# A change to a kernel

A Trainium2 kernel in raw Bass. Each change is traced through the code before it is run; then its result is given, and at the end why.

## The inputs

From the reference program:

~~~python
kernel_name = 'mk_flamingo_gated_d4_seqx_r8_b2e90d'
~~~

The reference program's inputs, by name, type and shape:

~~~text
x: float32 [8, 128, 128]
ctx_1024: float32 [8, 77, 128]
g_xattn: float32 [4]
g_ffn: float32 [4]
L0_xattn_W: float32 [128, 128]
L0_xattn_b: float32 [128]
L0_ffn_clip_x: float32 [1]
L0_ffn_clip_down: float32 [1]
L0_ffn_w_gate: float32 [352, 128]
L0_ffn_w_up: float32 [352, 128]
L0_ffn_w_down: float32 [128, 352]
L1_xattn_Wq: float32 [128, 128]
L1_xattn_bq: float32 [128]
L1_xattn_Wk: float32 [128, 128]
L1_xattn_bk: float32 [128]
L1_xattn_Wv: float32 [128, 128]
L1_xattn_bv: float32 [128]
L1_xattn_Wo: float32 [128, 128]
L1_xattn_bo: float32 [128]
L1_ffn_w_gate: float32 [512, 128]
L1_ffn_w_up: float32 [512, 128]
L1_ffn_w_down: float32 [128, 512]
L2_xattn_w_sim: float32 [384]
L2_xattn_b_sim: float32 [1]
L2_xattn_W_qv: float32 [512, 128]
L2_xattn_b_qv: float32 [128]
L2_ffn_w_gate: float32 [352, 128]
L2_ffn_w_up: float32 [352, 128]
L2_ffn_w_down: float32 [128, 352]
L3_xattn_w_q: float32 [128, 128]
L3_xattn_w_k: float32 [128, 128]
L3_xattn_w_v: float32 [128, 128]
L3_xattn_w_o: float32 [128, 128]
L3_ffn_W_in: float32 [128, 512]
L3_ffn_b_in: float32 [512]
L3_ffn_W_out: float32 [512, 128]
L3_ffn_b_out: float32 [128]
~~~

## The kernel

This version passes the check below. Parts that the changes do not touch are left out, as marked.

~~~python
from contextlib import ExitStack
import concourse.bass as bass
from concourse import mybir
F32 = mybir.dt.float32
BF16 = mybir.dt.bfloat16
ALU = mybir.AluOpType
ACT = mybir.ActivationFunctionType
AX = mybir.AxisListType
P = 128
B = 8
HB = B // 2
HT = HB * P
S = 77
# ... lines 14 to 16 left out
ROUND = 12582912.0
# ... lines 18 to 30 left out
        self.units = B // unit_batches
        self.cols = self.per_quad * S
# ... lines 33 to 44 left out
H1 = Heads(8, 2)
H3 = Heads(16, 1)
UPDATES = [2, 2, H1.units, B, 2, 2, H3.units, 3]
XR = [sum(UPDATES[:l]) for l in range(9)]
ZTN = {0: 0, 2: 2, 4: 4, 5: 6, 6: 8}
# ... lines 50 to 54 left out
def flamingo_stack(nc, x, ctx_in, g_xattn, g_ffn,
# ... lines 56 to 59 left out
    with ExitStack() as ctx:
        def sb(name, shape, dt=F32):
            return ctx.enter_context(nc.sbuf_tensor(name, shape, dt))
        def bank(name, shape=(P, 512), dt=F32):
            return ctx.enter_context(nc.psum_tensor(name, list(shape), dt))
        X = sb("X", [P, B, P])
        Z = sb("Z", [P, B, P])
        ZT = sb("ZT", [P, B, P])
        ZQ = sb("ZQ", [P, B, P])
        ZCT = sb("ZCT", [P, B, P], BF16)
        TMP = sb("TMP", [P, B, P])
# ... lines 71 to 79 left out
        identb = sb("identb", [P, P], BF16)
        ones = sb("ones", [P, P])
        gates = sb("gates", [P, 8])
        tg = sb("tg", [P, 8])
        zero = sb("zero", [P, 1])
        rnd = sb("rnd", [P, 1])
        minus_rh = sb("minus_rh", [P, 1])
# ... lines 87 to 91 left out
        H = sb("H", [P, 4096])
# ... lines 93 to 97 left out
        CT = sb("CT", [P, B, S])
# ... lines 99 to 147 left out
        hmask3 = sb("hmask3", [P, H3.per_quad])
        KT1 = A2[:, 0 * B * S:1 * B * S].rearrange("p (b s) -> p b s", b=B)
        KB1 = sb("KB1", [P, B, H1.per_quad, S])
        KT3 = A2[:, 1 * B * S:2 * B * S].rearrange("p (b s) -> p b s", b=B)
        KB3 = sb("KB3", [P, B, H3.per_quad, S])
# ... lines 153 to 156 left out
        QT = TMP
# ... lines 158 to 165 left out
        WF1c = sb("WF1c", [P, 12, P], BF16)
        WF1T = sb("WF1T", [P, 12, P], BF16)
        wsum = sb("wsum", [P, 3])
        wmean = sb("wmean", [P, 3])
# ... lines 170 to 173 left out
        wneg = sb("wneg", [P, 2])
        wcap = sb("wcap", [P, 1])
# ... lines 176 to 182 left out
        td1 = sb("td1", [P, 1])
        w3col = sb("w3col", [P, 3])
        bsim = sb("bsim", [1, 1])
        R2T = sb("R2T", [P, B, S])
# ... lines 187 to 207 left out
        w2a, w2s, w2i, w2m = (t[:, 0:NW2] for t in (f4a, f4s, f4i, f4m))
        W2N, W2U, W2A = (H[:, k * NW2 * 16:(k + 1) * NW2 * 16] for k in range(3))
# ... lines 210 to 218 left out
        WINT = sb("WINT", [P, 4, P])
        wina = sb("wina", [P, 4])
        wins = sb("wins", [P, 4])
        wini = sb("wini", [P, 4])
        bin3 = sb("bin3", [P, 4])
        WOUT = sb("WOUT", [P, 4, P])
        WOUTd = sb("WOUTd", [P, 4, P])
        wouta = sb("wouta", [P, 4])
        wouts = sb("wouts", [P, 4])
        wouti = sb("wouti", [P, 4])
        bout = sb("bout", [1, P])
        tbo = sb("tbo", [P, P])
        SB4 = bank("SB4", (P, 4, 512))
        SBK = [SB4[:, i, :] for i in range(4)]
        TB = [bank(f"TB{i}") for i in range(2)]
# ... lines 234 to 239 stand in the diff
        s_a0_relu = signal("a0_relu")
# ... lines 241 to 260 left out
        s_ct = signal("ct")
# ... lines 262 to 292 left out
        s_h2t = signal("h2t")
# ... lines 294 to 301 left out
        s_kb3 = signal("kb3")
# ... lines 303 to 307 left out
        s_ld_a2 = signal("ld_a2")
# ... lines 309 to 313 left out
        s_ld_f3 = signal("ld_f3")
# ... lines 315 to 324 left out
        s_qt = signal("qt")
        s_qt_psum = signal("qt_psum")
        s_r2t = signal("r2t")
# ... lines 328 to 333 left out
        s_tbo = signal("tbo")
        s_tbo_psum = signal("tbo_psum")
# ... lines 336 to 353 left out
        s_wf1_code = signal("wf1_code")
        s_wf1_mean = signal("wf1_mean")
        s_wf1_psum = signal("wf1_psum")
        s_wf1_sum = signal("wf1_sum")
        s_wf1t = signal("wf1t")
# ... lines 359 to 363 left out
        s_wf2_abs = signal("wf2_abs")
        s_wf2_n = signal("wf2_n")
        s_winr = signal("winr")
        s_winr_psum = signal("winr_psum")
        s_win_scale = signal("win_scale")
        s_wf2_q = signal("wf2_q")
        s_wf2_scale = signal("wf2_scale")
# ... lines 371 to 379 left out
        s_zct0 = signal("zct0")
        s_zct3 = signal("zct3")
        s_zht = signal("zht")
        s_zt = signal("zt")
        s_zt_psum = signal("zt_psum")
# ... lines 385 to 458 left out
        def _(eng):
            v = nc.gpsimd
            steps = [0]
            def step(ins):
                steps[0] += 1
                ins.then_inc(s_pool_step, 1)
            def settle():
                eng.wait_ge(s_pool_step, steps[0])
# ... lines 467 to 477 left out
            v.tensor_copy(identb[:, :], ident[:, :]).then_inc(s_consts, 1)
# ... lines 479 to 493 left out
            def block_keys(hd, kt, kb, mask, name, after, batches=range(B)):
                eng.wait_ge(s_kt, after)
                for b in batches:
                    v.tensor_tensor(
               kb[:, b, :, :], kt[:, b, :].unsqueeze(1).to_broadcast([P, hd.per_quad, S]),
               mask[:, :].unsqueeze(2).to_broadcast([P, hd.per_quad, S]), ALU.mult).then_inc(name, 1)
            v.memset(WD2T[:, 2, :], 0.0).then_inc(s_pads, 1)
            v.memset(SP[:, :, :].rearrange("p u (b k) -> p (u b) k", b=2)[:, :, H1.width:H1.pad], 0.0).then_inc(s_pads, 1)
            v.memset(V1[:, :, :, H1.e:H1.e + 1], 1.0).then_inc(s_v_ones, 1)
            v.memset(V3[:, :, :, H3.e:H3.e + 1], 1.0).then_inc(s_v_ones, 1)
# ... lines 504 to 508 left out
            eng.wait_ge(s_zct0, 2)
# ... lines 510 to 512 left out
            def add_bias(row, gate, normalised):
                step(v.tensor_tensor(row[:, :], row[:, :], tg[:, gate:gate + 1].to_broadcast([P, P]), ALU.mult))
                settle()
                eng.wait_ge(s_z_ready, normalised)
                v.tensor_tensor(X[:, :, :], X[:, :, :], row[:, :].unsqueeze(1).to_broadcast([P, B, P]),
                                ALU.add).then_inc(s_x_biased, 1)
            eng.wait_ge(s_ld_a1, 128)
            eng.wait_ge(s_gates_act, 1)
            add_bias(bo1, 1, 6 * HB)
            def blocks(t):
# ... lines 523 to 531 stand in the diff
            step(v.tensor_tensor(W2U, W2A, W2N, ALU.add))
            settle()
            step(v.tensor_tensor(W2N, W2A, W2U, ALU.subtract))
            settle()
            v.tensor_tensor(WF2[:, :, :], blocks(W2N), spread(w2m), ALU.mult).then_inc(s_wf2_q, 1)
            eng.wait_ge(s_win_scale, 2)
            win, wout = (t[:, :, :].rearrange("p c d -> p (c d)") for t in (WIN, WOUT))
            step(v.tensor_tensor(WIN[:, :, :], WINT[:, :, :], wini[:, :].unsqueeze(2).to_broadcast([P, 4, P]), ALU.mult))
            step(v.tensor_tensor(WOUT[:, :, :], WOUT[:, :, :], wouti[:, :].unsqueeze(2).to_broadcast([P, 4, P]),
                                 ALU.mult))
            settle()
            for op in (ALU.add, ALU.subtract):
                for t in (win, wout):
                    step(v.tensor_tensor(t, t, rnd[:, :].to_broadcast([P, 4 * P]), op))
# ... lines 546 to 552 stand in the diff
            v.memset(H2P[0][:, :, I0:384], 0.0).then_inc(s_pads, 1)
            rsqrt(4, 0)
# ... lines 555 to 582 left out
            eng.wait_ge(s_tbo, 1)
            v.tensor_tensor(XB[:, :, :], X[:, :, :],
                            tbo[:, :].unsqueeze(1).to_broadcast([P, B, P]), ALU.add).then_inc(s_xb, 1)
        @block.scalar
        def _(eng):
            act = nc.scalar.activation
            def evac(dst, src, name):
                act(dst, src, ACT.Copy).then_inc(name, 1)
# ... lines 591 to 599 left out
            eng.wait_ge(s_zt_psum, 1)
            evac(ZT[:, 0:HB, :], OB[0][:, :].rearrange("p (b d) -> p b d", d=P), s_zt)
            eng.wait_ge(s_ld_b0, 32)
            for g in range(2):
                eng.wait_ge(s_tq_psum, g + 1)
                act(TQT[:, g * HB:(g + 1) * HB, :],
                    SBK[1 + g][:, 0:HB * S].rearrange("p (b s) -> p b s", s=S),
                    ACT.Identity, bias=b0col[:, 0:1]).then_inc(s_tqt, 1)
            def half(t, g):
                return t[:, g * HB:(g + 1) * HB, :]
            def cols(bank_, n=P, count=HB):
                return bank_[:, 0:count * n].rearrange("p (b d) -> p b d", d=n)
            def z_transposed(l, g):
                eng.wait_ge(s_zt_psum, ZTN[l] + g + 1)
                evac(half(ZT, g), cols(TB[g]), s_zt)
            eng.wait_ge(s_zt_psum, 2)
            evac(half(ZT, 1), cols(OB[1]), s_zt)
            def exponentials(g):
                eng.wait_ge(s_s_sub, g + 1)
                act(half(PR, g), half(PR, g), ACT.Exp).then_inc(s_s_exp, 1)
# ... lines 620 to 631 left out
            act(tg[:, :], gates[:, :], ACT.Tanh).then_inc(s_gates_act, 1)
            act(clip_e[:, :], clips[:, :], ACT.Exp, scale=-1.0).then_inc(s_gates_act, 1)
# ... lines 634 to 641 left out
            for k in range(3):
                act(WF1r[:, 512 * k:512 * (k + 1)], WF1[:, 4 * k:4 * k + 4, :].rearrange("p c d -> p (c d)"),
                    ACT.Abs, accum_out=wsum[:, k:k + 1]).then_inc(s_wf1_sum, 1)
            eng.wait_ge(s_w3t_psum, 1)
            evac(W3T[:, :, :], cols(TB[0]), s_w3t)
            for g, src in enumerate((TB[1], SBK[3])):
                eng.wait_ge(s_ct2_psum, g + 1)
                act(CR[:, g * HB:(g + 1) * HB, :],
                    src[0:1, 0:HB * S].rearrange("p (b s) -> p b s", s=S),
                    ACT.Identity, bias=bsim[0:1, 0:1]).then_inc(s_cr, 1)
# ... lines 652 to 666 left out
            for g in range(2):
                eng.wait_ge(s_kt_psum, g + 1)
                act(half(KT1, g), SBK[g][:, 0:HB * S].rearrange("p (b s) -> p b s", s=S),
                    ACT.Identity, bias=bk1[:, 0:1]).then_inc(s_kt, 1)
            z_transposed_for_codes(0)
            eng.wait_ge(s_wf1_scale, 1)
            for k in range(3):
                act(WF1r[:, 512 * k:512 * (k + 1)], WF1[:, 4 * k:4 * k + 4, :].rearrange("p c d -> p (c d)"),
                    ACT.Copy, scale=wscale[:, k:k + 1], bias=ROUND).then_inc(s_wf1_sum, 1)
# ... lines 676 to 680 left out
            act(bq1s[:, :], bq1[:, :], ACT.Copy, scale=float(H1.e) ** -0.5).then_inc(s_act_step, 1)
            for n in range(6):
# ... lines 683 to 687 left out
                act(SG[0:r, n * HT:(n + 1) * HT], SBK[2 * (n % 2)][0:r, :],
                    ACT.Silu, scale=gs0[0:r, c:c + 1]).then_inc(s_silu, 1)
            eng.wait_ge(s_v_psum, 3)
            evac(V3[:, 0:HB, :, 0:H3.e].rearrange("p b h e -> p (b h) e"),
                 OB[1][0:S, :].rearrange("p (k e) -> p k e", e=H3.e), s_v)
            eng.wait_ge(s_wf1_round, 1)
            act(WF1c[:, :, :].rearrange("p c d -> p (c d)"), WF1r[:, 0:1536], ACT.Copy,
                bias=-ROUND).then_inc(s_wf1_code, 1)
            for n in range(6):
                r = I0C[n % 3]
                if n == 1:
                    eng.wait_ge(s_winr_psum, 1)
                    evac(WINT[:, :, :], cols(SBK[0]), s_winr)
# ... lines 701 to 706 stand in the diff
            eng.wait_ge(s_v_psum, 4)
            evac(V3[:, HB:B, :, 0:H3.e].rearrange("p b h e -> p (b h) e"),
                 SBK[3][0:S, :].rearrange("p (k e) -> p k e", e=H3.e), s_v)
# ... lines 710 to 735 stand in the diff
                        for i in range(2):
# ... lines 737 to 742 stand in the diff
                        eng.wait_ge(s_a_ot, n - 1)
                        src = (OB if k <= hd.units else TB)[1][:, 0:hd.ub * P].rearrange("p (b d) -> p b d", d=P)
                        if obias is not None:
                            act(OT[:, 0:hd.ub, :], src, ACT.Identity, bias=obias).then_inc(s_a_ote, 1)
                        else:
                            evac(OT[:, 0:hd.ub, :], src, s_a_ote)
                    if k == hd.units and between is not None:
# ... lines 750 to 758 stand in the diff
                eng.wait_ge(s_wf2_psum, 1)
                evac(WF2T[:, 0:4, :], cols(SBK[0]), s_wf2t)
                eng.wait_ge(s_wf2_psum, 2)
                evac(WF2T[:, 4:6, :], cols(SBK[1], count=2), s_wf2t)
                nc.scalar.preload_act_table(ACT.Silu)
            attention(2, H1, float(H1.e) ** -0.5, bq1s[:, 0:1], bv1[:, 0:1], 0, early_f1, weights_f2)
# ... lines 765 to 773 left out
            def silu1(b):
                eng.wait_ge(s_f1_gs, b // HB + 1)
                eng.wait_ge(s_gu, 6 + b + 1)
                act(SG[:, b * 512:(b + 1) * 512], SBK[2 * (b % 2)][:, :], ACT.Silu,
                    scale=gs1[:, b:b + 1]).then_inc(s_silu, 1)
            def scale1(n):
                eng.wait_ge(s_f1_cs, n + 1)
                for b in ((0, 1), (2, 3), (4, 5), (6,), (7,))[n]:
                    act(HQ[:, b * 512:(b + 1) * 512], H[:, b * 512:(b + 1) * 512], ACT.Copy,
                        scale=cs1[:, b:b + 1], bias=ROUND).then_inc(s_f1_q, 1)
            def codes1(b):
                eng.wait_ge(s_h1t_psum, b + 1)
                act(HC[:, b * 512:(b + 1) * 512], TB[b % 2][:, :], ACT.Copy,
                    bias=-ROUND).then_inc(s_h1_code_late, 1)
# ... lines 788 to 814 left out
            for g in range(2):
                eng.wait_ge(s_s_sub, 2 + g + 1)
                act(half(PR, g), half(PR, g), ACT.Exp).then_inc(s_s_exp, 1)
            eng.wait_ge(s_bt_sub, 1)
            act(be[:, 1, :], be[:, 0, :], ACT.Exp, accum_out=bm[:, 1:2]).then_inc(s_bt_exp, 1)
# ... lines 820 to 823 left out
            eng.wait_ge(s_kb3, B)
# ... lines 825 to 827 left out
            def f4_abs(n, nb):
                at = slice(n % 2 * W4, n % 2 * W4 + nb * 16)
                eng.wait_ge(s_f4_n, n + 1)
                act(F4A[:, at], F4N[:, at], ACT.Abs, scale=4194304.0).then_inc(s_f4_abs, 1)
# ... lines 832 to 845 left out
            z_transposed(5, 1)
# ... lines 847 to 850 left out
            silu2(range(6, 8))
# ... lines 852 to 859 stand in the diff
            eng.wait_ge(s_f3_gs, 1)
            for n in range(8):
                g, c = divmod(n, 4)
                eng.wait_ge(s_gu, 22 + n + 1)
                act(H[:, n * HT:(n + 1) * HT], SBK[n % 4][:, :], ACT.Gelu,
                    scale=gs3[:, c:c + 1], bias=bin3[:, c:c + 1]).then_inc(s_gelu, 1)
            eng.wait_ge(s_f3_qi, 1)
            for n in range(4, 8):
                act(SG[:, n * HT:(n + 1) * HT], H[:, n * HT:(n + 1) * HT],
                    ACT.Copy, scale=qi[:, 3:4], bias=ROUND).then_inc(s_f3_q, 1)
        @block.vector
        def _(eng):
# ... lines 872 to 874 left out
            def step(ins):
                steps[0] += 1
                ins.then_inc(s_dve_step, 1)
                return steps[0]
            def settle():
                eng.wait_ge(s_dve_step, steps[0])
            def half(t, g):
                return t[:, g * HB:(g + 1) * HB, :]
            def hb(g):
                return slice(g * HB, (g + 1) * HB)
            def cols(bank_, n=P, count=HB):
                return bank_[:, 0:count * n].rearrange("p (b d) -> p b d", d=n)
            def absmax(dst, src, axis=AX.X):
                return v.tensor_reduce(dst, src, axis, ALU.max, apply_absolute_value=True)
# ... lines 889 to 900 left out
            def normalise(l, g):
                eng.wait_ge(s_rstd, 2 * l + g + 1)
                for b in range(g * HB, (g + 1) * HB):
                    ts(Z[:, b, :], X[:, b, :], meanvar[:, b, 0:1], rstd[:, b:b + 1],
                       ALU.subtract, ALU.mult).then_inc(s_z_ready, 1)
# ... lines 906 to 911 left out
            def global_max(k, src, axis):
                absmax(pm[:, 0:1], src, axis).then_inc(s_g_pm, 1)
# ... lines 914 to 926 left out
           mask[:, :], ident[:, :].rearrange("p (q h e) -> p h q e", q=4, e=hd.e), AX.XY, ALU.add).then_inc(s_hmasks, 1)
# ... lines 928 to 992 left out
            v.reciprocal(wscale[:, :], wmean[:, :]).then_inc(s_wf1_scale, 1)
# ... lines 994 to 998 left out
            for g in range(2):
# ... lines 1000 to 1004 left out
                ts(half(ZCT, g), half(ZQ, g), ROUND, None, ALU.subtract).then_inc(s_zct0, 1)
# ... lines 1006 to 1018 left out
            absmax(pm[:, 0:1], hm[:, 0:6], AX.X).then_inc(s_g_pm, 1)
# ... lines 1020 to 1031 left out
            def rounded(n, scaled_done):
                r = I0C[n % 3]
                eng.wait_ge(s_dve_step, scaled_done)
                ts(HQ[0:r, n * HT:(n + 1) * HT], SG[0:r, n * HT:(n + 1) * HT], -128.0, ROUND,
                   ALU.max, ALU.add).then_inc(s_f0_q, 1)
            done = scaled(0)
            for n in range(6):
                after = scaled(n + 1) if n < 5 else None
                if n == 0:
                    eng.wait_ge(s_wf1_code, 1)
# ... lines 1042 to 1044 left out
            for g in range(2):
                eng.wait_ge(s_f0_o, g + 1)
                step(stt(half(TMP, g), cols(OB[g]), hscale[:, 0:1],
# ... lines 1048 to 1055 stand in the diff
                    if l == 2 and u == 0:
                        eng.wait_ge(s_x_biased, 1)
                    eng.wait_ge(s_a_y, n + 1)
                    b = slice(u * hd.ub, (u + 1) * hd.ub)
                    stt(X[:, b, :], OB[1][:, 256:256 + hd.ub * P].rearrange("p (b d) -> p b d", d=P),
                        tg[:, gate:gate + 1], X[:, b, :], ALU.mult, ALU.add).then_inc(s_x_ready, 1)
                def divide(u):
                    n = units_before + u
                    eng.wait_ge(s_a_o, n + 1)
                    o = OB[0][:, 0:hd.ub * hd.out].rearrange("p (k e) -> p k e", e=hd.e + 1)
                    k = hd.ub * hd.n
                    step(v.reciprocal(rcu[:, 0:k], o[:, :, hd.e]))
                    settle()
                    if n > 0:
                        eng.wait_ge(s_a_ot, n)
                    tt(ON[:, 0:hd.ub, :].rearrange("p b (h e) -> p (b h) e", e=hd.e), o[:, :, 0:hd.e],
                       rcu[:, 0:k].unsqueeze(2).to_broadcast([P, k, hd.e]), ALU.mult).then_inc(s_a_on, 1)
# ... lines 1073 to 1093 left out
                def stats_of_unit(u):
                    eng.wait_ge(s_x_ready, XR[l] + u + 1)
# ... lines 1096 to 1106 stand in the diff
                        stats_of_unit(k - 2)
                        if (k - 1) * hd.ub == HB:
                            mean_and_variance(0)
# ... lines 1110 to 1143 stand in the diff
            def z_scale(g, done):
                eng.wait_ge(s_f1_tiny, g + 1)
                eng.wait_ge(s_dve_step, done)
                return step(stt(qd1[:, hb(g)], am1[:, hb(g)], 1.0 / 127.0, dtiny[:, hb(g)], ALU.mult, ALU.max))
            def z_inverse(g, done):
                eng.wait_ge(s_dve_step, done)
                return step(v.reciprocal(qi1[:, hb(g)], qd1[:, hb(g)]))
# ... lines 1151 to 1153 left out
            def z_codes(g, done):
                eng.wait_ge(s_dve_step, done)
                ts(half(ZC, g), half(ZQ, g), ROUND, ROUND, ALU.add, ALU.subtract).then_inc(s_z_q, 1)
            def gate_factor1(g):
                eng.wait_ge(s_rstd, 6 + g + 1)
                b = hb(g)
                stt(gs1[:, b], qd1[:, b], wneg[:, 0:1], rstd[:, b], ALU.mult, ALU.mult).then_inc(s_f1_gs, 1)
            def limits1(g):
                eng.wait_ge(s_rstd, 6 + g + 1)
                b = hb(g)
                cap = step(stt(li1[:, b], qd1[:, b], wcap[:, 0:1], rstd[:, b], ALU.mult, ALU.mult))
                step(stt(ut1[:, b], qd1[:, b], td1[:, 0:1], rstd[:, b], ALU.mult, ALU.mult))
                eng.wait_ge(s_dve_step, cap)
                return step(v.reciprocal(lim1[:, b], li1[:, b]))
            inverse_of_half = [0, 0]
            def first_half_f1():
                inverse_of_half[0] = z_inverse(0, z_scale(0, largest_z(0)))
# ... lines 1171 to 1177 stand in the diff
                tt(H[:, b * 512:(b + 1) * 512], SBK[2 * (b % 2) + 1][:, :],
                   SG[:, b * 512:(b + 1) * 512], ALU.mult).then_inc(s_h_ready, 1)
            def top1(b):
                eng.wait_ge(s_h_ready, 6 + b + 1)
                return step(absmax(hm1[:, b:b + 1], H[:, b * 512:(b + 1) * 512]))
# ... lines 1183 to 1188 left out
            def code_scale1(n, done):
                eng.wait_ge(s_dve_step, done)
                v.reciprocal(cs1[:, pieces(n)], hr1[:, pieces(n)]).then_inc(s_f1_cs, 1)
            def codes1(b):
                eng.wait_ge(s_h1t_psum, b + 1)
                ts(HC[:, b * 512:(b + 1) * 512], TB[b % 2][:, :], ROUND, None, ALU.subtract).then_inc(s_h1_code, 1)
# ... lines 1195 to 1197 left out
            def update1(b):
                at = b % HB if b < HB + 2 else b - (HB + 2)
                bank_ = OB[1] if HB <= b < HB + 2 else OB[0]
                stt(X[:, b, :], bank_[:, at * P:(at + 1) * P], co1[:, b:b + 1], X[:, b, :],
                    ALU.mult, ALU.add).then_inc(s_x_ready, 1)
# ... lines 1203 to 1294 left out
            def fp4_top(n):
                at, src = fp4_blocks(n)
# ... lines 1297 to 1322 left out
            def fp4_numbers(n, done):
                at, src = fp4_blocks(n)
# ... lines 1325 to 1338 left out
            def added4(g):
                eng.wait_ge(s_a2_y, g + 1)
                stt(half(X, g), cols(SBK[g]), tg[:, 2:3], half(X, g), ALU.mult, ALU.add).then_inc(s_x_ready, 1)
            def token_stats(l, b):
                return step(v.bn_stats(stats[:, b, :], X[:, b, :]))
            def added5(g):
                eng.wait_ge(s_f2_o, g + 1)
                stt(half(X, g), cols(OB[g]), tg[:, 6:7], half(X, g), ALU.mult, ALU.add).then_inc(s_x_ready, 1)
# ... lines 1347 to 1376 left out
            scale = fp4_scale(2, top)
# ... lines 1378 to 1381 left out
            for q in range(1, 4):
                top = fp4_top(2 + q)
                scale = fp4_scale(2 + q, top)
# ... lines 1385 to 1393 left out
            for i in range(2):
                at = W4 + i * I0
                tt(H2P[1][:, 2 + i, 0:I0].rearrange("p (k s) -> p k s", s=16),
                   F4N[:, at:at + I0].rearrange("p (k s) -> p k s", s=16),
                   f4s[:, at // 16:at // 16 + I0 // 16].unsqueeze(2).to_broadcast([P, I0 // 16, 16]),
# ... lines 1399 to 1410 stand in the diff
            settle()
# ... lines 1412 to 1415 left out
            step(v.reciprocal(qi[:, 2:3], qs[:, 2:3]))
# ... lines 1417 to 1421 left out
            for g in range(2):
                ts(half(ZT, g), half(ZQ, g), ROUND, None, ALU.subtract).then_inc(s_zct3, 1)
            ts(gs3[:, :], wins[:, :], qs[:, 2:3], None, ALU.mult).then_inc(s_f3_gs, 1)
# ... lines 1425 to 1431 left out
            v.reciprocal(qi[:, 3:4], qs[:, 3:4]).then_inc(s_f3_qi, 1)
# ... lines 1433 to 1451 left out
            for n, (b0, b1) in enumerate(LAST):
                eng.wait_ge(s_f3_o, n + 1)
                stt(TMP[:, b0:b1, :], cols((OB[0], OB[1], TB[0])[n], count=b1 - b0), hscale[:, 1:2], XB[:, b0:b1, :], ALU.mult, ALU.add).then_inc(s_x_ready, 1)
        @block.tensor
        def _(eng):
            mm = nc.tensor.matmul
            tr = nc.tensor.transpose
            def half(t, g):
                return t[:, g * HB:(g + 1) * HB, :]
            def halves(g):
                return [(i, g * HB + i) for i in range(HB)]
            def keep_busy(n, bank_):
                for _ in range(n):
                    mm(bank_[:, :], identb[:, :], identb[:, :].unsqueeze(1).to_broadcast([P, 4, P]),
                       start=True, stop=True)
# ... lines 1467 to 1474 left out
            tr(SBK[0][:, 0:P], W0[:, :], ident[:, :]).then_inc(s_w0t_psum, 1)
            def transpose_z(l, g, n, src=None, name=s_z_ready, sig=s_zt_psum, banks=TB):
                eng.wait_ge(name, n)
                for i, b in halves(g):
                    last = tr(banks[g][:, i * P:(i + 1) * P], (src or Z)[:, b, :], ident[:, :])
                last.then_inc(sig, 1)
# ... lines 1481 to 1527 left out
            eng.wait_ge(s_ld_a2, 64)
# ... lines 1529 to 1533 left out
            mm(SBK[2][:, 0:3], ones[:, :], wsum[:, :], start=True, stop=True).then_inc(s_wf1_mean, 1)
# ... lines 1535 to 1547 left out
            mm(SBK[3][:, 0:P], ones[:, :], diag[:, :], start=True, stop=True).then_inc(s_wf0_psum, 1)
# ... lines 1549 to 1575 left out
            for n in range(6):
# ... lines 1577 to 1580 left out
                if c == 0:
                    eng.wait_ge(s_zct0, g + 1)
# ... lines 1583 to 1587 left out
                mm(SBK[2 * (n % 2)][0:r, :], WF0T[:, c, 0:r], rhs, start=True, stop=True)
                mm(SBK[2 * (n % 2) + 1][0:r, :], WF0T[:, 3 + c, 0:r], rhs, start=True, stop=True).then_inc(s_gu, 1)
            eng.wait_ge(s_v, 2)
            values_of(W3T[:, 2, :], OB[1], 0)
            global_max(1)
            eng.wait_ge(s_ld_f3, 112)
# ... lines 1594 to 1604 stand in the diff
                        last = mm(OB[g][:, i * P:(i + 1) * P], HC[0:r, at:at + P], WD0T[0:r, c, :],
                                  start=(c == 0 and i == 0), stop=(c == 2), skip_group_check=True)
                last.then_inc(s_f0_o, 1)
            eng.wait_ge(s_h_ready, 6)
# ... lines 1609 to 1638 stand in the diff
                    if u > 0:
                        eng.wait_ge(s_a_sub, 2 * n)
                    for i in range(hd.ub):
                        b = u * hd.ub + i
                        for j in range(4):
                            q = slice(QUAD * j, QUAD * (j + 1))
                            last = mm(SBK[j][:, i * hd.cols:(i + 1) * hd.cols], QT[q, b, :],
                                      kb[q, b, :, :].rearrange("p h s -> p (h s)"), start=True, stop=True)
                    last.then_inc(s_a_s, 1)
                def transpose_probabilities(u):
# ... lines 1649 to 1656 stand in the diff
                            last = tr(TB[(3 * n + t) % 2][:, (k - k0) * P:(k - k0 + 1) * P],
                                      SP[:, u % 2, k * P:(k + 1) * P], ident[:, :])
                        last.then_inc(s_a_t, 1)
                def apply_values(u):
                    n = units_before + u
                    if u == 0:
                        eng.wait_ge(vname, vcount)
                        eng.wait_ge(s_tbo, 1)
                    else:
                        eng.wait_ge(s_a_on, n)
                    eng.wait_ge(s_a_te, 3 * (n + 1))
                    for i in range(hd.ub):
                        for c in range(hd.ch):
                            h0 = first_head(hd, c)
                            k = min(3, hd.n - h0) * (hd.e + 1)
                            at = i * hd.out + h0 * (hd.e + 1)
                            last = mm(OB[0][:, at:at + k], PTT[:, u % 2, i * hd.ch + c, :],
                                      vc[:, u * hd.ub + i, c, 0:k], start=(c == 0), stop=(c == hd.ch - 1),
                                      skip_group_check=True)
# ... lines 1676 to 1681 stand in the diff
                        last = tr((OB if u < hd.units - 1 else TB)[1][:, i * P:(i + 1) * P], ON[:, i, :], ident[:, :])
                    last.then_inc(s_a_ot, 1)
                def output(u):
                    eng.wait_ge(s_a_ote, units_before + u + 1)
                    if u == hd.units - 1:
                        eng.wait_ge(s_x_ready, x_before + u)
                    for i in range(hd.ub):
                        o = OB[1][:, 256 + i * P:256 + (i + 1) * P]
# ... lines 1690 to 1701 stand in the diff
                        elif k == hd.units:
                            transpose_weights_f2()
                    if k >= 2:
# ... lines 1705 to 1711 stand in the diff
                    if l == 2 and k > hd.units:
# ... lines 1713 to 1719 stand in the diff
                eng.wait_ge(s_wf2_q, 1)
                for c in range(6):
                    last = tr(SBK[c // 4][:, (c % 4) * P:(c % 4 + 1) * P], WF2Q[:, c * P:(c + 1) * P], ident[:, :])
# ... lines 1723 to 1733 left out
            def transpose_z_codes(g):
                eng.wait_ge(s_z_q, g + 1)
                eng.wait_ge(s_a_te, 3 * H1.units)
# ... lines 1737 to 1741 left out
            eng.wait_ge(s_wf1t, 3)
# ... lines 1743 to 1773 left out
            def down1(b):
                if b == 0:
                    eng.wait_ge(s_a_on, H1.units)
# ... lines 1777 to 1840 left out
            tr(TB[1][:, 0:B], bt[:, :], ident[0:B, 0:B]).then_inc(s_bt_col, 1)
# ... lines 1842 to 1869 left out
            for b in range(B):
                if b == 2:
                    transpose_z(5, 1, 2, ZQ, s_f4_done)
                if b % HB == 0:
                    eng.wait_ge(s_zt, ZTN[5] + b // HB + 1)
# ... lines 1875 to 1883 left out
                mm(SBK[2 * (b % 2) + 1][:, 2 * P:I0], ZT[:, b, :], WF2T[:, 5, 0:96], start=True, stop=True).then_inc(s_gu, 1)
            def down2(b):
                eng.wait_ge(s_h2t, b + 1)
# ... lines 1887 to 1891 left out
            for b in range(B):
# ... lines 1893 to 1902 left out
                if b >= 2:
                    eng.wait_ge(s_h2t, b - 1)
                else:
                    eng.wait_ge(s_zt, ZTN[5] + 2)
                for c in range(3):
                    last = tr(TB[b % 2][:, c * P:(c + 1) * P], H2P[b // HB][:, b % HB, c * P:(c + 1) * P], ident[:, :])
# ... lines 1909 to 1914 stand in the diff
            eng.wait_ge(s_a_sub, 2 * (H1.units + H3.units))
            eng.wait_ge(s_a_on, H1.units + H3.units)
            eng.wait_ge(s_a_te, 3 * (H1.units + H3.units))
            transpose_z(7, 0, 14 * HB + HB, sig=s_zc_psum)
            keep_busy(16, SBK[0])
            transpose_z(7, 1, 14 * HB + 2 * HB, sig=s_zc_psum)
            keep_busy(2, SBK[0])
# ... lines 1922 to 1972 left out
~~~

## The check

Each version is built for the chip and then run in the instruction-level simulator with its race detector on. The run must end, and the outputs must be finite and agree with the reference within bounds. A version can fail by a data race, a semaphore race, a deadlock, NaN or inf, wrong values, a read of memory that it has not written, or a refusal by the build. The simulator fills memory that was never written with NaN and refuses most reads of bytes that still belong to an earlier tile.

## Change 1, to the kernel above

~~~diff
--- before.py
+++ after.py
@@ -234,6 +234,7 @@
         OB = [bank(f"OB{i}") for i in range(2)]
         TBb = [t[:, :].bitcast(BF16) for t in TB]
         OB1b = OB[1][:, :].bitcast(BF16)
+        SBK2b = SBK[2].bitcast(BF16)
         def signal(name):
             return ctx.enter_context(nc.semaphore(name))
         s_a0_o = signal("a0_o")
@@ -523,9 +524,11 @@
                 return t.rearrange("p (k s) -> p k s", s=16)
             def spread(t):
                 return t.unsqueeze(2).to_broadcast([P, NW2, 16])
+            block_keys(H3, KT3, KB3, hmask3, s_kb3, 4, range(0, HB))
             eng.wait_ge(s_wf2_scale, 2)
             eng.wait_ge(s_x_ready, XR[2])
             v.tensor_tensor(blocks(W2N), WF2[:, :, :], spread(w2i), ALU.mult).then_inc(s_wf2_n, 1)
+            block_keys(H3, KT3, KB3, hmask3, s_kb3, 4, range(HB, B))
             eng.wait_ge(s_wf2_abs, 2)
             step(v.tensor_tensor(W2A, W2A, minus_rh[:, :].to_broadcast([P, NW2 * 16]), ALU.subtract))
             settle()
@@ -546,7 +549,6 @@
                 settle()
             v.tensor_tensor(WOUTd[:, :, :], WOUT[:, :, :],
                             wouts[:, :].unsqueeze(2).to_broadcast([P, 4, P]), ALU.mult).then_inc(s_win_code, 1)
-            block_keys(H3, KT3, KB3, hmask3, s_kb3, 4)
             rsqrt_and_guard(3, 0, 1e-5 / 127.0, s_f1_tiny)
             rsqrt_and_guard(3, 1, 1e-5 / 127.0, s_f1_tiny)
             eng.wait_ge(s_wf1_code, 1)
@@ -701,6 +703,7 @@
                 eng.wait_ge(s_f0_q, n + 1)
                 act(HC[0:r, n * HT:(n + 1) * HT], HQ[0:r, n * HT:(n + 1) * HT],
                     ACT.Copy, bias=-ROUND).then_inc(s_h_code, 1)
+            nc.scalar.preload_act_table(ACT.Exp)
             for g in range(2):
                 eng.wait_ge(s_kt_psum, g + 3)
                 evac(half(KT3, g), SBK[g][:, 0:HB * S].rearrange("p (b s) -> p b s", s=S), s_kt)
@@ -710,26 +713,29 @@
             for k in range(3):
                 eng.wait_ge(s_wf1_psum, k + 1)
                 evac(WF1T[:, 4 * k:4 * k + 4, :],
-                     TBb[k % 2][:, 0:HT].rearrange("p (b d) -> p b d", d=P), s_wf1t)
+                     (TBb[0], TBb[1], SBK2b)[k][:, 0:HT].rearrange("p (b d) -> p b d", d=P), s_wf1t)
             def less_mean(l, g, batches=None):
                 for b in batches or range(g * HB, (g + 1) * HB):
                     eng.wait_ge(s_ln_aggr, 2 * HB * l + b + 1)
                     act(Z[:, b, :], X[:, b, :], ACT.Identity, scale=-1.0,
                         bias=meanvar[:, b, 0:1]).then_inc(s_z_ready, 1)
             def attention(l, hd, qscale, qbias, obias, units_before, early=None, between=None):
-                for g in range(2):
-                    z_transposed(l, g)
+                def inputs(g):
+                    eng.wait_ge(s_zt_psum, ZTN[l] + g + 1)
+                    evac(half(ZT, g), cols((TB[0], OB[1])[g]), s_zt)
+                def queries(g):
                     eng.wait_ge(s_qt_psum, 2 * (l // 4) + g + 1)
+                    src = cols((TB[0], OB[1])[g])
                     if qbias is not None:
                         eng.wait_ge(s_act_step, 1)
-                        act(half(QT, g), cols(TB[g]), ACT.Identity, bias=qbias, scale=qscale).then_inc(s_qt, 1)
+                        act(half(QT, g), src, ACT.Identity, bias=qbias, scale=qscale).then_inc(s_qt, 1)
                     else:
-                        act(half(QT, g), cols(TB[g]), ACT.Copy, scale=qscale).then_inc(s_qt, 1)
+                        act(half(QT, g), src, ACT.Copy, scale=qscale).then_inc(s_qt, 1)
+                inputs(0)
+                queries(0)
                 if l == 2:
-                    eng.wait_ge(s_wf2_n, 1)
-                    act(W2A, W2N, ACT.Abs, scale=4194304.0).then_inc(s_wf2_abs, 1)
-                    eng.wait_ge(s_wf2_abs, 1)
-                    act(W2A, W2A, ACT.Relu, bias=minus_rh[:, 0:1]).then_inc(s_wf2_abs, 1)
+                    inputs(1)
+                    queries(1)
                 for k in range(hd.units + 2):
                     n = units_before + k
                     if k < hd.units:
@@ -737,6 +743,8 @@
                             eng.wait_ge(s_a_sub, 2 * n + i + 1)
                             part = SP[:, k % 2, hd.piece_at(i):hd.piece_at(i) + PIECE]
                             act(part, part, ACT.Exp).then_inc(s_a_exp, 1)
+                    if k == 0 and l == 6:
+                        inputs(1)
                     if k == hd.units and early is not None:
                         early()
                     if k >= 2:
@@ -750,9 +758,16 @@
                         between()
                     if k < hd.units:
                         for i, (k0, k1) in enumerate(GROUPS):
+                            if k == 0 and l == 6 and i == 2:
+                                queries(1)
                             eng.wait_ge(s_a_t, 3 * n + i + 1)
                             evac(PTT[:, k % 2, k0:k1, :], cols(TB[(3 * n + i) % 2], count=k1 - k0), s_a_te)
-            nc.scalar.preload_act_table(ACT.Exp)
+                    if l == 2 and k == 0:
+                        eng.wait_ge(s_wf2_n, 1)
+                        act(W2A, W2N, ACT.Abs, scale=4194304.0).then_inc(s_wf2_abs, 1)
+                    if l == 2 and k == 1:
+                        eng.wait_ge(s_wf2_abs, 1)
+                        act(W2A, W2A, ACT.Relu, bias=minus_rh[:, 0:1]).then_inc(s_wf2_abs, 1)
             def early_f1():
                 less_mean(3, 0)
             def weights_f2():
@@ -852,8 +867,8 @@
             f4_abs(4, NB4)
             h2_transposed(range(0, 4))
             f4_abs(5, NB4)
+            nc.scalar.preload_act_table(ACT.Exp)
             h2_transposed(range(4, 8))
-            nc.scalar.preload_act_table(ACT.Exp)
             attention(6, H3, float(H3.e) ** -0.5, None, None, H1.units)
             nc.scalar.preload_act_table(ACT.Gelu)
             z_transposed_for_codes(4)
@@ -1048,8 +1063,10 @@
                          wd0row[:, :].unsqueeze(1).to_broadcast([P, HB, P]), ALU.mult, ALU.mult))
                 settle()
                 tt(half(X, g), half(TMP, g), half(X, g), ALU.add).then_inc(s_x_ready, 1)
+                if g == 1:
+                    normalise(2, 0)
                 stats_of(2, g, XR[1] + g + 1)
-            def attention(l, hd, units_before, first_half, behind):
+            def attention(l, hd, units_before, first_half, behind, between):
                 gate = l // 2
                 def update(u):
                     n = units_before + u
@@ -1096,11 +1113,14 @@
                     for b in range(u * hd.ub, (u + 1) * hd.ub):
                         step(v.bn_stats(stats[:, b, :], X[:, b, :]))
                 for k in range(-1, hd.units + 2):
+                    if k == 1:
+                        divide(0)
                     if k + 1 < hd.units:
                         maxima_and_differences(k + 1)
+                        between(k + 1)
                     if k == hd.units:
                         first_half()
-                    if 1 <= k <= hd.units:
+                    if 2 <= k <= hd.units:
                         divide(k - 1)
                     if k >= 2:
                         update(k - 2)
@@ -1110,34 +1130,37 @@
                     if k == hd.units:
                         behind()
                 mean_and_variance(1)
-            normalise(2, 0)
-            normalise(2, 1)
             eng.wait_ge(s_ld_f2, 80)
             step(absmax(w2a, WF2[:, :, :]))
-            settle()
-            step(ts(w2s, w2a, 1.0 / 6.0, 1e-12, ALU.mult, ALU.max))
-            settle()
-            v.reciprocal(w2i, w2s).then_inc(s_wf2_scale, 1)
-            ts(w2m, w2s, -1.0, None, ALU.mult).then_inc(s_wf2_scale, 1)
-            eng.wait_ge(s_winr, 1)
-            step(absmax(wina[:, :], WINT[:, :, :]))
-            eng.wait_ge(s_ld_f3, 112)
-            step(absmax(wouta[:, :], WOUT[:, :, :]))
-            settle()
-            step(ts(wins[:, :], wina[:, :], 1e-8, 1.0 / 127.0, ALU.max, ALU.mult))
-            step(ts(wouts[:, :], wouta[:, :], 1e-8, 1.0 / 127.0, ALU.max, ALU.mult))
-            settle()
-            v.reciprocal(wini[:, :], wins[:, :]).then_inc(s_win_scale, 1)
-            v.reciprocal(wouti[:, :], wouts[:, :]).then_inc(s_win_scale, 1)
-            eng.wait_ge(s_ld_a2, 64)
-            eng.wait_ge(s_ct, 2)
-            ts(R2T[:, :, :], CT[:, :, :], w3col[:, 2:3], w3col[:, 0:1], ALU.mult, ALU.add).then_inc(s_r2t, 1)
-            step(ts(wneg[:, :], wmean[:, 0:2], -1.0, None, ALU.mult))
-            step(ts(wcap[:, :], wmean[:, 1:2], 127.0e5, None, ALU.mult))
-            settle()
-            step(ts(td1[:, :], wneg[:, 1:2], wmean[:, 2:3], tg[:, 5:6], ALU.mult, ALU.mult))
-            eng.wait_ge(s_tbo_psum, 1)
-            ts(tbo[:, :], OB[0][:, 0:P], tg[:, 7:8], None, ALU.mult).then_inc(s_tbo, 1)
+            normalise(2, 1)
+            def weights_between(u):
+                if u == 0:
+                    settle()
+                    step(ts(w2s, w2a, 1.0 / 6.0, 1e-12, ALU.mult, ALU.max))
+                    settle()
+                    v.reciprocal(w2i, w2s).then_inc(s_wf2_scale, 1)
+                    ts(w2m, w2s, -1.0, None, ALU.mult).then_inc(s_wf2_scale, 1)
+                    eng.wait_ge(s_tbo_psum, 1)
+                    ts(tbo[:, :], OB[0][:, 0:P], tg[:, 7:8], None, ALU.mult).then_inc(s_tbo, 1)
+                if u == 2:
+                    eng.wait_ge(s_winr, 1)
+                    step(absmax(wina[:, :], WINT[:, :, :]))
+                    eng.wait_ge(s_ld_f3, 112)
+                    step(absmax(wouta[:, :], WOUT[:, :, :]))
+                    settle()
+                    step(ts(wins[:, :], wina[:, :], 1e-8, 1.0 / 127.0, ALU.max, ALU.mult))
+                    step(ts(wouts[:, :], wouta[:, :], 1e-8, 1.0 / 127.0, ALU.max, ALU.mult))
+                    settle()
+                    v.reciprocal(wini[:, :], wins[:, :]).then_inc(s_win_scale, 1)
+                    v.reciprocal(wouti[:, :], wouts[:, :]).then_inc(s_win_scale, 1)
+                if u == 3:
+                    eng.wait_ge(s_ld_a2, 64)
+                    eng.wait_ge(s_ct, 2)
+                    ts(R2T[:, :, :], CT[:, :, :], w3col[:, 2:3], w3col[:, 0:1], ALU.mult, ALU.add).then_inc(s_r2t, 1)
+                    step(ts(wneg[:, :], wmean[:, 0:2], -1.0, None, ALU.mult))
+                    step(ts(wcap[:, :], wmean[:, 1:2], 127.0e5, None, ALU.mult))
+                    settle()
+                    step(ts(td1[:, :], wneg[:, 1:2], wmean[:, 2:3], tg[:, 5:6], ALU.mult, ALU.mult))
             def largest_z(g):
                 eng.wait_ge(s_z_ready, 6 * HB + HB * (g + 1))
                 return step(absmax(am1[:, hb(g)], half(Z, g)))
@@ -1171,7 +1194,7 @@
             def codes_f1():
                 z_codes(0, z_times(0, inverse_of_half[0]))
                 gate_factor1(0)
-            attention(2, H1, 0, first_half_f1, codes_f1)
+            attention(2, H1, 0, first_half_f1, codes_f1, weights_between)
             limits1(0)
             def inner1(b):
                 eng.wait_ge(s_silu, 6 + b + 1)
@@ -1399,12 +1422,14 @@
                    ALU.mult).then_inc(s_f4_last, 1)
             normalise(6, 0)
             added5(1)
-            normalise(6, 1)
+            def second_inputs(u):
+                if u == 0:
+                    normalise(6, 1)
             def first_half_f3():
                 normalise(7, 0)
                 eng.wait_ge(s_z_ready, 15 * HB)
                 step(absmax(pm[:, 1:2], half(Z, 0), AX.XY))
-            attention(6, H3, H1.units, first_half_f3, lambda: None)
+            attention(6, H3, H1.units, first_half_f3, lambda: None, second_inputs)
             normalise(7, 1)
             eng.wait_ge(s_z_ready, 16 * HB)
             step(absmax(gm2[:, 0:1], half(Z, 1), AX.XY))
@@ -1594,11 +1619,19 @@
             for c in range(4):
                 last = tr(SBK[0][:, c * P:(c + 1) * P], WIN[:, c, :], ident[:, :])
             last.then_inc(s_winr_psum, 1)
-            keep_busy(6, SBK[2])
+            keep_busy(3, SBK[2])
+            eng.wait_ge(s_wf1_code, 1)
+            eng.wait_ge(s_zct0, 2)
+            for k in range(3):
+                for c in range(4):
+                    last = tr((TBb[0], TBb[1], SBK2b)[k][:, c * P:(c + 1) * P], WF1c[:, 4 * k + c, :], identb[:, :])
+                last.then_inc(s_wf1_psum, 1)
             eng.wait_ge(s_v, 3)
             for g in range(2):
                 for c in range(3):
                     r = I0C[c]
+                    if g + c > 0:
+                        keep_busy(2, SBK[3])
                     eng.wait_ge(s_h_code, 3 * g + c + 1)
                     for i in range(HB):
                         at = (3 * g + c) * HT + i * P
@@ -1609,30 +1642,25 @@
             eng.wait_ge(s_winr, 1)
             keys(W3T[:, 1, :])
             values_of(W3T[:, 2, :], SBK[3], 1)
-            eng.wait_ge(s_wf1_code, 1)
-            eng.wait_ge(s_zct0, 2)
-            for k in range(3):
-                if k == 2:
-                    eng.wait_ge(s_wf1t, 1)
-                for c in range(4):
-                    last = tr(TBb[k % 2][:, c * P:(c + 1) * P], WF1c[:, 4 * k + c, :], identb[:, :])
-                last.then_inc(s_wf1_psum, 1)
+            keep_busy(4, SBK[0])
             def attention(l, hd, wq, wo, kb, kname, vc, vname, vcount, units_before, x_before):
+                qn = 2 * (l // 4)
+                def inputs(g):
+                    transpose_z(l, g, HB * (2 * l + g + 1), banks=(TB[0], OB[1]))
+                def queries(g):
+                    eng.wait_ge(s_zt, ZTN[l] + g + 1)
+                    mm((TB[0], OB[1])[g][:, :], wq, half(ZT, g).rearrange("p b t -> p (b t)"),
+                       start=True, stop=True).then_inc(s_qt_psum, 1)
                 eng.wait_ge(s_kt, 4)
-                if l == 6:
-                    keep_busy(8, SBK[1])
                 if l == 2:
                     eng.wait_ge(s_v, 4)
                     eng.wait_ge(s_wf1t, 3)
-                for g in range(2):
-                    transpose_z(l, g, HB * (2 * l + g + 1))
-                    eng.wait_ge(s_zt, ZTN[l] + g + 1)
-                    mm(TB[g][:, :], wq, half(ZT, g).rearrange("p b t -> p (b t)"), start=True, stop=True).then_inc(s_qt_psum, 1)
+                    inputs(0)
+                queries(0)
                 eng.wait_ge(kname, B)
                 if l == 2:
                     eng.wait_ge(s_x_ready, XR[2])
                     mm(OB[0][:, 0:P], ones[0:1, :], bout[:, :], start=True, stop=True).then_inc(s_tbo_psum, 1)
-                qn = 2 * (l // 4)
                 def scores(u):
                     n = units_before + u
                     eng.wait_ge(s_qt, qn + (u * hd.ub) // HB + 1)
@@ -1649,8 +1677,8 @@
                     n = units_before + u
                     for t, (k0, k1) in enumerate(GROUPS):
                         eng.wait_ge(s_a_exp, 2 * n + min(t, 1) + 1)
-                        if u == 0:
-                            eng.wait_ge(s_qt, qn + 2)
+                        if l == 6 and u == 0 and t == 2:
+                            queries(1)
                         if 3 * n + t >= 2:
                             eng.wait_ge(s_a_te, 3 * n + t - 1)
                         for k in range(k0, k1):
@@ -1676,6 +1704,7 @@
                     last.then_inc(s_a_o, 1)
                 def transpose_heads(u):
                     eng.wait_ge(s_a_on, units_before + u + 1)
+                    eng.wait_ge(s_qt, qn + 2)
                     if 0 < u < hd.units - 1:
                         eng.wait_ge(s_x_ready, x_before + u)
                     for i in range(hd.ub):
@@ -1690,12 +1719,20 @@
                         last = mm(o, OT[:, i, :], wo, start=True, stop=True)
                     last.then_inc(s_a_y, 1)
                 scores(0)
-                keep_busy(10, OB[1])
+                if l == 2:
+                    inputs(1)
+                    keep_busy(5, TB[1])
+                    queries(1)
+                    keep_busy(6, TB[1])
+                else:
+                    keep_busy(15, TB[1])
                 for k in range(hd.units + 2):
+                    if k == 1:
+                        apply_values(0)
                     if k + 1 < hd.units:
                         scores(k + 1)
-                    if k == 0:
-                        keep_busy(5, OB[1])
+                    if l == 6 and k == 0:
+                        inputs(1)
                     if k >= hd.units:
                         if l == 6:
                             keep_busy(3 if k == hd.units else 2, SBK[0])
@@ -1705,7 +1742,7 @@
                         transpose_heads(k - 2)
                     if l == 2 and k > hd.units:
                         transpose_weights_later()
-                    if 1 <= k <= hd.units:
+                    if 2 <= k <= hd.units:
                         apply_values(k - 1)
                     if k >= 2:
                         output(k - 2)
@@ -1713,7 +1750,8 @@
                         transpose_z_codes(0)
                     if k < hd.units:
                         transpose_probabilities(k)
-                    if k < 2:
+                    if k == 1:
+                        eng.wait_ge(s_qt, qn + 2)
                         keep_busy(4, OB[1])
             def transpose_weights_f2():
                 eng.wait_ge(s_a_sub, 2 * H1.units)
@@ -1909,6 +1947,8 @@
                 last.then_inc(s_h2t_psum, 1)
                 if b >= 1:
                     down2(b - 1)
+            eng.wait_ge(s_h2t, B - 1)
+            transpose_z(6, 0, HB * 13, banks=(TB[0], OB[1]))
             down2(B - 1)
             attention(6, H3, W3T[:, 0, :], W3T[:, 3, :], KB3, s_kb3, VC3, s_vc3_placed, 16 * N_PLACE3,
                       H1.units, XR[6])
~~~

### Trace

1. Hunks in order.
 - `SBK2b`: a BF16 view of `SBK[2]`.
 - Pool: `block_keys(H3…)` is split in two around the `W2N` multiply and moved ahead of the F2 weight work.
 - ACT: the Exp preload moves before the `KT3` evacuations; `WF1T` piece 2 is read from `SBK2b`; attention inputs and queries are split over `TB[0]`/`OB[1]`; the `W2A` Abs/Relu move to the ends of k=0 and k=1; the second Exp preload moves up.
 - DVE: `normalise(2,0)` moves inside the layer-0 update; `divide(0)` goes to the head of k=1; `between` spreads weight work over units 0, 2, 3; `normalise(6,1)` runs at u=0.
 - PE: WF1 transposes are earlier, on TB0, TB1, SBK2; `keep_busy(2, SBK[3])` goes between down products; `keep_busy(4, SBK[0])` follows `values_of`; attention is reordered; layer 6's first transpose precedes `down2(B-1)`.

2. `SBK2b`. `SBK[2]` is `SB4[:, 2, :]`, 512 fp32, one 2 KiB bank, so the view has 1024 BF16 columns and `0:HT` (512) fits. `transpose` into a BF16 view of PSUM is the form `TBb` already takes. Columns pair up evenly at c*128, which meets the Trainium skill's PSUM condition for 2-byte transposes. Legal.

3. Pool order. Do the moved keys cycle? The first half waits for `s_kt` 4, which ACT supplies from `KT3` before its attention. Next comes `s_wf2_scale` 2 from DVE `weights_between(0)`, after `maxima_and_differences(0)`, which needs PE `scores(0)`. PE `scores(0)` needs `s_qt` 1, `XR[2]` and the layer-1 keys, none of them from the moved Pool code as printed. `s_wf2_abs` 2 comes at the end of ACT k=1, and `s_wf2_q` is wanted by PE only at k=4. `s_win_scale` 2 comes from DVE u=2 (loop k=1), before `first_half_f1` at k=4 needs `s_f1_tiny`. No cycle in the printed lines.

4. Layer 2, start of attention. H1 has 4 units of 2 batches, and `ZTN[2]` = 2. PE `inputs(0)` waits for `s_z_ready` 20 and writes TB0. ACT waits for `s_zt_psum` 3, evacuates and gives `s_zt` 3. PE `queries(0)` waits for 3, then ACT raises `s_qt` to 1. PE `scores(0)` asks for 0+0+1 = 1. PE `inputs(1)` waits for 24 (`normalise(2,1)`, which DVE reaches without PE) and writes OB1, whose layer-0 reader on DVE is earlier than that count. ACT then reaches `s_qt` 2; `scores(2)` wants 2. `keep_busy(5, TB[1])` and `(6, TB[1])` follow `eng.wait_ge(s_wf1t, 3)`, so the WF1T reads of TB1 are over. Both are closed.

5. OB0 for `tbo`. PE writes it before `scores(0)`; DVE reads it in u=0 and raises `s_tbo`; `apply_values(0)` has `eng.wait_ge(s_tbo, 1)`. In order. `divide(0)` on DVE stands before `maxima_and_differences(2)`, and PE puts `apply_values(0)` before `scores(2)`: matched. ACT's `s_a_te` 3 comes at the end of its k=0 and needs only PE's k=0 transposes.

6. Layer 6, with 8 units of one batch. PE waits for `s_h2t` 7 and `s_z_ready` 52, then writes TB0, whose last H2 user was b=6. `normalise(6,0)` precedes `added5(1)` on DVE, so it does not need `down2(7)`. `inputs(1)` waits for 56, after `added5(1)` read OB1. `queries(1)` at t=2 waits for `s_zt` 10; ACT did `inputs(1)` after its k=0 exponentials, and its `queries(1)` at i=2 precedes its wait for the third `s_a_t`. `scores(4)` needs `s_qt` 4 at k=3. `transpose_heads` has the added `s_qt` wait before OB1 is reused, and so does `keep_busy(4, OB[1])`. It holds together.

7. DVE `normalise(2,0)` before `stats_of(2,1,…)`. It waits for `s_rstd` 5, and the Pool lines that raise it (510 to 512) are left out, as is `stats_of`. The statistics of half 0 precede it on DVE, and no printed line makes Pool wait for half 1. Open, with nothing against it.

8. WF1 transposes moved up. They wait for `s_wf1_code` 1 and `s_zct0` 2. TB0, TB1 and SBK2 must be free. SBK2's last Silu read precedes the `s_g_pm` round of `global_max(1)`. The bank of `global_max` is left out, so its DVE read against TB0/TB1 cannot be judged. Until ACT evacuates them, PE writes OB, SBK3, SBK0 and SBK1 only, and `s_wf1t` 3 guards the first TB and SBK2 reuse.

9. `keep_busy(2, SBK[3])` between down products. The last SBK3 reader is the DVE multiply of n=5, finished before the maximum that `global_max(1)` consumes. The V values for SBK3 are written later in the queue. No conflict.

10. `keep_busy(4, SBK[0])`. What stands around it on PE?
 `eng.wait_ge(s_winr, 1)`
 `keys(W3T[:, 1, :])`
 `values_of(W3T[:, 2, :], SBK[3], 1)`
 `keep_busy(4, SBK[0])`
 `eng.wait_ge(s_kt, 4)` (first in `attention`).
 The keys' product is read on ACT by `eng.wait_ge(s_kt_psum, g + 3)` and `evac(half(KT3, g), SBK[g][:, 0:HB * S]…, s_kt)`. For g=0 that is SBK0 columns 0:308. `keep_busy` does `mm(bank_[:, :], identb…, start=True)` over all 512 columns of SBK0. The signal that says SBK0 has been read is `s_kt` 3, and its printed wait comes after these four matmuls. `s_winr` covers only the earlier WINT read. In the previous code PE went from `values_of` to TB transposes and then `s_kt` 4, without touching SBK0.

11. Could timing or another wait close this? ACT meets `nc.scalar.preload_act_table(ACT.Exp)` just before the g=0 evacuation, now placed there by the same change; the Trainium skill puts a table switch at about 2.66 µs with its drain. PE needs only the second keys product and the values before overwriting SBK0. Its `s_h_code` 6 wait was met before that, about when ACT begins the preload. So `KT3` half 0 can be read during or after the overwrite. The skill also says a TensorE write and a ScalarE read in one bank and quadrant at once is a collision. Only a wait for `s_kt` 3 inside `values_of` (body left out) would order it. The neighbouring calls put their waits outside it, as `eng.wait_ge(s_v, 2)` shows.

12. Weighing. The attention reordering, the Pool split and the early layer-6 transpose close by printed waits. The global-max bank and `s_rstd` stay unseen. The filler matmuls into SBK0 have no printed order against ACT's read of the layer-3 keys, and the preload widens the window. The race detector should report this before the corrupted keys show as wrong values. The forecast is a data race on SBK0.

Verdict before the run: it fails with a data race (chance of passing: 22 in 100).

### Result

The version failed with a data race.

~~~text
PsumBankConflict: PSUM bank conflict (core 0): Activation READ(SB4) and the earlier PE WRITE(SB4) both use PSUM bank 0, partitions 0-31, and nothing orders them: the earlier instruction is PE instruction #201 and engine Activation is only synchronized with PE instructions through #192.
Prior Instruction I-1983 :  PE Matmult out=[dt.float32@SB4_set:[[2048, 128], [1, 512]]] in=[dt.bfloat16@identb_set:[[128, 128], [0, 4], [1, 128]], dt.bfloat16@identb_set:[[128, 128], [1, 128]]] start_tensor_calc=True stop_tensor_calc=True tile_size=(128, 128) tile_position=(0, 0) 
Current Instruction I-421 : ACT Activation wait:S[kt_psum]>=3 out=[dt.float32@A2_set+616:[[3072, 128], [1, 308]]] in=[dt.float32@SB4_set:[[2048, 128], [1, 308]], 0, 1, 0] func=ActivationFunctionType.Copy  update:S[kt]++1
~~~

## Trying a fix

Step 10 found this fault: `keep_busy(4, SBK[0])` is PE instruction #201, and the ACT read is the g=0 `evac` into `KT3`, waiting for `kt_psum` 3 in bank 0. The repair must put `s_kt` 3, given by that read, before the fillers.

~~~diff
--- before.py
+++ after.py
@@ -1643,4 +1643,5 @@
             keys(W3T[:, 1, :])
             values_of(W3T[:, 2, :], SBK[3], 1)
+            eng.wait_ge(s_kt, 3)
             keep_busy(4, SBK[0])
             def attention(l, hd, wq, wo, kb, kname, vc, vname, vcount, units_before, x_before):
~~~

`KT1` raises `s_kt` to 2 and the g=0 read of bank 0 raises it to 3, so the fillers now start after that read. The wait adds no cycle: PE already waited for `s_kt` 4 next, with only the fillers between. The g=1 read uses bank 1. What remains is a second fault behind this one, in the reordered attention or in left-out lines; the printed waits there appear to close. Chance of passing: 76 in 100.

The patched version passed the check.

The run confirms that the wait for `s_kt` 3 cures the fault, and that neither another race nor a deadlock lay behind it in the simulator; the patched version was not run on a chip. PE instruction #201 is one matmul, so it is one of the four fillers and not the whole `keep_busy` call. The four fillers stay, but can no longer overlap ACT's preload or its g=0 read. Placing them after the `s_kt` 4 wait would also order them, and would hold them behind the g=1 read too.

## Why change 1 failed

The PSUM page of the Trainium skill decides the case: two engines that use one bank and quadrant need a semaphore between them, whatever the columns and even where the written data is never used. Before the change PE issued nothing into SBK0 between the keys and its `s_kt` 4 wait. On a chip, unordered fillers could raise a collision error with wrong read data, or finish first and leave identity products as keys.

The trace in hindsight. The forecast was right, and steps 10 and 11 decided it by the same pair that the message names. Two statements were loose.

Step 4 says "which DVE reaches without PE". `normalise(2,1)` stands behind `eng.wait_ge(s_f0_o, g + 1)`, so it needs count 2 from PE. PE issued those products earlier, so the conclusion stands.

Step 11 says "Only a wait for `s_kt` 3". A wait for 4 at that place would order the pair too.

Steps 7, 8 and 11 rested on left-out lines. The failing run settles step 11's doubt: nothing inside `values_of` ordered the read. The patched version's pass shows no race or deadlock at the `global_max` bank or the `s_rstd` order in the simulator; it does not tell which bank that is, and it says nothing of the chip.

To carry over. When dummy matmuls are added to keep PE busy, take the last real product in that PSUM bank, find the engine that evacuates it, and check that before the first filler, not after the last, PE waits for that evacuation's semaphore or for another signal that can come only after the evacuation.
